# Edge-phase gating moved from the Vector engine to the Scalar engine, with a new gate semaphore between them

A Trainium2 kernel in raw Bass, reviewed for correctness before it was run.

## The reference

~~~python
import numpy as np
import jax
import jax.numpy as jnp
def _softmax(x, axis=-1):
    return jax.nn.softmax(x, axis=axis)
def _gelu(x):
    return jax.nn.gelu(x, approximate=True)
def _silu(x):
    return jax.nn.silu(x)
def _sigmoid(x):
    return jax.nn.sigmoid(x)
def _layernorm(x, axis=-1, eps=1e-05):
    m = jnp.mean(x, axis=axis, keepdims=True)
    v = jnp.var(x, axis=axis, keepdims=True)
    return (x - m) / jnp.sqrt(v + eps)
def _scatter_add(tgt, idx, src, axis=0):
    return tgt.at[idx].add(src)
def _segment_sum(src, seg, n):
    return jax.ops.segment_sum(src, seg, n)
kernel_name = 'mk_gnn_resnorm_d2_gnn_r8_e47116'
def setup_inputs(seed: int=0):
    np.random.seed(seed)
    _w = jnp.asarray
    def _rec_inputs():
        import jax
        import jax.numpy as jnp
        _gk = jax.random.key(seed)
        x = -0.0001006 + 1 * jax.random.normal(jax.random.fold_in(_gk, 1), (6250, 96), jnp.float32)
        src = jax.random.randint(jax.random.fold_in(_gk, 2), (100000,), 0, 6250, jnp.int32)
        dst = jax.random.randint(jax.random.fold_in(_gk, 3), (100000,), 0, 6250, jnp.int32)
        _o = jnp.argsort(dst, stable=True)
        src = src[_o]
        dst = dst[_o]
        edge_attr_32 = 0.000196303 + 1.00016 * jax.random.normal(jax.random.fold_in(_gk, 11), (100000, 32), jnp.float32)
        edge_weight = jax.random.uniform(jax.random.fold_in(_gk, 13), (100000,), jnp.float32, 0.0, 1)
        return (x, src, dst, edge_attr_32, edge_weight)
    x, src, dst, edge_attr_32, edge_weight = _rec_inputs()
    def _L0_gnn_setup():
        import jax, jax.numpy as jnp
        import numpy as np
        N, E = (6250, 100000)
        ND, ED = (96, 32)
        def _gelu(x):
            return jax.nn.gelu(x, approximate=False)
        key = jax.random.key(seed)
        ks = jax.random.split(key, 16)
        s = lambda fan_in: 1.0 / np.sqrt(fan_in)
        inp = {'x': jax.random.normal(ks[0], (N, ND), jnp.float32), 'edge_index': jax.random.randint(ks[1], (2, E), 0, N, jnp.int32), 'edge_attr': jax.random.normal(ks[2], (E, ED), jnp.float32), 'mW1': jax.random.uniform(ks[3], (ND + ED, ND), jnp.float32, -s(ND + ED), s(ND + ED)), 'mb1': jnp.zeros((ND,), jnp.float32), 'mW2': jax.random.uniform(ks[4], (ND, ND), jnp.float32, -s(ND), s(ND)), 'mb2': jnp.zeros((ND,), jnp.float32), 'gW1': jax.random.uniform(ks[5], (ND + ED, ND), jnp.float32, -s(ND + ED), s(ND + ED)), 'gb1': jnp.zeros((ND,), jnp.float32), 'gW2': jax.random.uniform(ks[6], (ND, 1), jnp.float32, -s(ND), s(ND)), 'gb2': jnp.zeros((1,), jnp.float32), 'uW1': jax.random.uniform(ks[7], (2 * ND, ND), jnp.float32, -s(2 * ND), s(2 * ND)), 'ub1': jnp.zeros((ND,), jnp.float32), 'uW2': jax.random.uniform(ks[8], (ND, ND), jnp.float32, -s(ND), s(ND)), 'ub2': jnp.zeros((ND,), jnp.float32), 'ln_g': jnp.ones((ND,), jnp.float32), 'ln_b': jnp.zeros((ND,), jnp.float32)}
        return inp
    _L0_gnn_all = _L0_gnn_setup()
    _L0_gnn_in = {k: v for k, v in _L0_gnn_all.items() if k in ('mW1', 'mb1', 'mW2', 'mb2', 'gW1', 'gb1', 'gW2', 'gb2', 'uW1', 'ub1', 'uW2', 'ub2', 'ln_g', 'ln_b')}
    del _L0_gnn_all
    def _L1_gnn_setup():
        import jax, jax.numpy as jnp
        import numpy as np
        N_NODES = 6250
        N_EDGES = 100000
        D_IN = 96
        D_OUT = 96
        key = jax.random.key(seed)
        k1, k2, k3 = jax.random.split(key, 3)
        x = jax.random.normal(k1, (N_NODES, D_IN), dtype=jnp.float32)
        edge_index = jax.random.randint(k2, (2, N_EDGES), 0, N_NODES, dtype=jnp.int64)
        edge_weight = jnp.ones((N_EDGES,), dtype=jnp.float32)
        W = jax.random.normal(k3, (D_IN, D_OUT), dtype=jnp.float32) * (1.0 / np.sqrt(D_IN))
        b = jnp.zeros((D_OUT,), dtype=jnp.float32)
        return {'x': x, 'edge_index': edge_index, 'edge_weight': edge_weight, 'W': W, 'b': b}
    _L1_gnn_all = _L1_gnn_setup()
    _L1_gnn_in = {k: v for k, v in _L1_gnn_all.items() if k in ('W', 'b')}
    del _L1_gnn_all
    return {'x': x, 'src': src, 'dst': dst, 'edge_attr_32': edge_attr_32, 'edge_weight': edge_weight, 'L0_gnn_mW1': _L0_gnn_in['mW1'], 'L0_gnn_mb1': _L0_gnn_in['mb1'], 'L0_gnn_mW2': _L0_gnn_in['mW2'], 'L0_gnn_mb2': _L0_gnn_in['mb2'], 'L0_gnn_gW1': _L0_gnn_in['gW1'], 'L0_gnn_gb1': _L0_gnn_in['gb1'], 'L0_gnn_gW2': _L0_gnn_in['gW2'], 'L0_gnn_gb2': _L0_gnn_in['gb2'], 'L0_gnn_uW1': _L0_gnn_in['uW1'], 'L0_gnn_ub1': _L0_gnn_in['ub1'], 'L0_gnn_uW2': _L0_gnn_in['uW2'], 'L0_gnn_ub2': _L0_gnn_in['ub2'], 'L0_gnn_ln_g': _L0_gnn_in['ln_g'], 'L0_gnn_ln_b': _L0_gnn_in['ln_b'], 'L1_gnn_W': _L1_gnn_in['W'], 'L1_gnn_b': _L1_gnn_in['b']}
def reference(x, src, dst, edge_attr_32, edge_weight, L0_gnn_mW1, L0_gnn_mb1, L0_gnn_mW2, L0_gnn_mb2, L0_gnn_gW1, L0_gnn_gb1, L0_gnn_gW2, L0_gnn_gb2, L0_gnn_uW1, L0_gnn_ub1, L0_gnn_uW2, L0_gnn_ub2, L0_gnn_ln_g, L0_gnn_ln_b, L1_gnn_W, L1_gnn_b):
    import jax
    import jax.numpy as jnp
    def _L0_gnn_ref(x, edge_index, edge_attr, mW1, mb1, mW2, mb2, gW1, gb1, gW2, gb2, uW1, ub1, uW2, ub2, ln_g, ln_b):
        import jax, jax.numpy as jnp
        import numpy as np
        N, E = (6250, 100000)
        ND, ED = (96, 32)
        def _gelu(x):
            return jax.nn.gelu(x, approximate=False)
        src, dst = (edge_index[0], edge_index[1])
        edge_input = jnp.concatenate([x[src], edge_attr], axis=-1)
        messages = _gelu(edge_input @ mW1 + mb1) @ mW2 + mb2
        gates = jax.nn.sigmoid(_gelu(edge_input @ gW1 + gb1) @ gW2 + gb2)
        aggregated = jax.ops.segment_sum(messages * gates, dst, num_segments=x.shape[0])
        combined = jnp.concatenate([x, aggregated], axis=-1)
        update = _gelu(combined @ uW1 + ub1) @ uW2 + ub2
        h = x + update
        mu = jnp.mean(h, axis=-1, keepdims=True)
        var = jnp.mean(jnp.square(h - mu), axis=-1, keepdims=True)
        return (h - mu) * jax.lax.rsqrt(var + 1e-05) * ln_g + ln_b
    def _L1_gnn_ref(x, edge_index, edge_weight, W, b):
        import jax, jax.numpy as jnp
        import numpy as np
        N_NODES = 6250
        N_EDGES = 100000
        D_IN = 96
        D_OUT = 96
        N = x.shape[0]
        row, col = (edge_index[0], edge_index[1])
        loop = jnp.arange(N, dtype=edge_index.dtype)
        row = jnp.concatenate([row, loop])
        col = jnp.concatenate([col, loop])
        ew = jnp.concatenate([edge_weight, jnp.ones((N,), dtype=edge_weight.dtype)])
        deg = jax.ops.segment_sum(ew, col, num_segments=N)
        dinv = jnp.where(deg > 0, jax.lax.rsqrt(deg), 0.0)
        norm = dinv[row] * ew * dinv[col]
        h = x @ W
        msg = h[row] * norm[:, None]
        out = jax.ops.segment_sum(msg, col, num_segments=N)
        return out + b
    edge_index = jnp.stack([src, dst])
    x = _layernorm(x + _L0_gnn_ref(x, edge_index, edge_attr_32, L0_gnn_mW1, L0_gnn_mb1, L0_gnn_mW2, L0_gnn_mb2, L0_gnn_gW1, L0_gnn_gb1, L0_gnn_gW2, L0_gnn_gb2, L0_gnn_uW1, L0_gnn_ub1, L0_gnn_uW2, L0_gnn_ub2, L0_gnn_ln_g, L0_gnn_ln_b), axis=-1)
    x = _layernorm(x + _L1_gnn_ref(x, edge_index, edge_weight, L1_gnn_W, L1_gnn_b), axis=-1)
    return x
_drawn_inputs = setup_inputs
def setup_inputs(seed=0):
    import zlib
    import numpy as np
    out = dict(_drawn_inputs(seed))
    spreads = {'L0_gnn_mb1': (0.0, 0.428),
     'L0_gnn_mb2': (0.0, 0.1),
     'L0_gnn_gb1': (0.0, 2.0),
     'L0_gnn_ub1': (0.0, 0.314),
     'L0_gnn_ub2': (0.0, 0.1),
     'L0_gnn_ln_g': (1.0, 0.2),
     'L0_gnn_ln_b': (0.0, 0.1),
     'L1_gnn_b': (0.0, 0.1)}
    factors = {'edge_attr_32': 3.863, 'L0_gnn_gW1': 8.0, 'L0_gnn_gW2': 8.0}
    for name, (base, spread) in spreads.items():
        noise = np.random.default_rng([zlib.crc32(name.encode()), seed]).standard_normal(out[name].shape)
        drawn = base * np.exp(spread * noise) if base else spread * noise
        out[name] = jnp.asarray(drawn.astype(out[name].dtype))
    for name, factor in factors.items():
        out[name] = (out[name] * factor).astype(out[name].dtype)
    return out
~~~

## The kernel before

This version passed the check below.

Parts that the change does not touch are left out, as marked.

~~~python
import concourse.bass as bass
from concourse import mybir
from contextlib import ExitStack
P = 128
N, E = 6250, 100000
ND, ED = 96, 32
TG = 8
GE = TG * P
TURNS = -(-E // (2 * GE))
NG = 2 * TURNS
NT = NG * TG
NB = -(-N // P)
NP = NB * P
W = 72
NW = -(-NP // W)
AW = NP + 2 * W
VC = ND + 2
HC = 2 * ND
SLOTS = 8
ROUNDS = NG // SLOTS
LEFT = NG % SLOTS
LAG = 2
LAST = 4
REST = NT - -(-E // P)
WD = 10
HH = -(-NB // 2)
HW = HH * WD
TW = TG * WD
EARLY = (3, 5, 7, 9)
RUNS = ((0, 1), (10, 1), (12, 7), (20, 3), (24, 1), (26, 1), (28, 1), (30, 1), (32, 1), (34, 1), (36, 1),
# ... lines 31 to 33 left out
DENSE = [g for first, n in RUNS for g in range(first, first + n)]
PAIRS = (1, 1) + 22 * (2,) + (1, 1)
NTURN = len(PAIRS)
BUFFER = (0, 2, 1)
NU = len(BUFFER)
UNITS = [sorted(range(sum(PAIRS[0:q]), sum(PAIRS[0:q + 1])), key=lambda d: BUFFER[d % NU]) for q in range(NTURN)]
NE = len(EARLY)
DONE_B = 39
LATE_B = NB - DONE_B
LATE_C = LATE_B * WD
GATHERED = list(EARLY) + [g for g in range(NG) if g not in DENSE and g not in EARLY]
CELL_AT = 2
BATCHES = NG - CELL_AT
MADE = 4
TWOS = MADE // 2 * BATCHES
READY = 2
SPILLS = [len(range(r, TWOS, READY)) for r in range(READY)]
CELLS = 2 * HW
EARLY_IN = {1: (0, 1), 3: (2, 3)}
EARLY_TURN = list(EARLY_IN)
TAKES = (0, 1, 4) + 21 * (2,) + (1, 2)
HOTS = 6
TURN_AFTER, PLACE_AFTER, SUMS_AFTER = (5, 3), (11, 7), 32
MAX_TURN = 6
TAIL = 3
LATE_TILES = 2
WCH = 26
CHUNK = 7
CHUNKS = NB // CHUNK
CHUNK_AT = [max(1, 2 * CHUNK * c - 2) for c in range(CHUNKS)]
EPS = 1e-5
ROOT_SEED = float(0x5F3759DF)
# ... lines 66 to 90 left out
def gnn_kernel(nc, t, out):
    fp32, i32, bf16 = mybir.dt.float32, mybir.dt.int32, mybir.dt.bfloat16
    ALU = mybir.AluOpType
    ACT = mybir.ActivationFunctionType
    AX = mybir.AxisListType.X
    ds = bass.ds
    x1s_table = nc.dram_tensor("x1s_table", [NP, ND], fp32, kind="Internal").ap()
    x1s_early = nc.dram_tensor("x1s_early", [(DONE_B + 1) * P, ND], fp32, kind="Internal").ap()
    b_table = nc.dram_tensor("b_table", [len(DENSE) * P, TG * CELLS], fp32, kind="Internal").ap()
    ctx = ExitStack()
    with ctx:
        def sb(name, shape, dt=fp32):
            return ctx.enter_context(nc.sbuf_tensor(name, shape, dt))
        def sem(name):
            return ctx.enter_context(nc.semaphore(name))
# ... lines 106 to 108 left out
        RING = 2 * MADE
        CELLS_AT = RING * 3 * P // 2
        READY_AT = CELLS_AT + RING * CELLS // 2
        EARLY_B = 2 * TG * LATE_C
        EARLY_LOW = EARLY_B + 2 * LATE_B * TW
        PAST_EARLY = EARLY_LOW + 2 * TG * P
# ... lines 115 to 143 left out
        UNIT = TG * CELLS
        EDGES = 2 * (GE + TG * HC + TG * VC)
# ... lines 146 to 162 left out
        feat = [edges_1[:, GE * u:GE * (u + 1)] for u in range(2)]
        hid = [edges_1[:, HID0 + TG * HC * u:HID0 + TG * HC * (u + 1)].rearrange("p (k c) -> p k c", k=TG) for u in range(2)]
        vals = [edges_1[:, VALS0 + TG * VC * u:VALS0 + TG * VC * (u + 1)].rearrange("p (k c) -> p k c", k=TG) for u in range(2)]
        unit_b = [large[:, UNIT * i:UNIT * (i + 1)] for i in BUFFER]
        stored_b = large[:, 0:NU * UNIT].rearrange("p (u h k x) -> p u h k x", u=NU, h=2, k=TG)
# ... lines 168 to 177 left out
        logit = [sb(f"logit{u}", [P, TG]) for u in range(2)]
        squash = [sb(f"squash{u}", [P, TG]) for u in range(2)]
        prod = sb("prod", [P, TG, ND])
        hot_ring = hot + [prod[:, :, 0:W]] + [a[:, 0:TG * W].rearrange("p (k w) -> p k w", k=TG)
# ... lines 182 to 194 left out
        w_part = sb("w_part", [P, NT, 3], bf16)
        far_rel = sb("far_rel", [P, TG])
        far_hot = shared[:, 3520:3520 + TG * W].rearrange("p (k w) -> p k w", k=TG)
        agg_t = sb("agg_t", [ND, 2 * P])
        h = sb("h", [P, LAST, ND])
        h_g = sb("h_g", [P, LAST, ND])
        h2 = sb("h2", [P, LAST, ND])
        h2_c = sb("h2_c", [P, LAST, ND])
        spare_g, spare_2, spare_c = [a[0:TW, :, :].rearrange("p m c -> p (m c)") for a in (h_g, h2, h2_c)]
        sum_rows = spare_g[:, 0:2 * ND]
        hot_node = spare_g[:, 2 * ND:2 * (ND + W)].rearrange("p (m w) -> p m w", m=2)
        early_rows = spare_2[:, 0:NE * ND].rearrange("p (e c) -> p e c", e=NE)
        early_node = spare_c[:, 0:NE * W].rearrange("p (e w) -> p e w", e=NE)
        xs = sb("xs", [P, ND])
        stats = sb("stats", [P, LAST + 2, 6])
        mv = sb("mv", [P, LAST + 2, 2])
        rin = sb("rin", [P, 2 * LAST + 2])
        root = sb("root", [P, 2 * LAST + 2])
        step = sb("step", [P, 2 * LAST + 2])
        deg = sb("deg", [P, LAST])
        def psum(name):
            return ctx.enter_context(nc.psum_tensor(name, [P, 512], fp32))
        def psum_pair(name):
            return ctx.enter_context(nc.psum_tensor(name, [P, 2, 512], fp32))
        ps_pair = [psum_pair("ps_xt"), psum_pair("ps_hid")]
        ps_xt, ps_hid = [[pair[:, k, :] for k in range(2)] for pair in ps_pair]
        XT, HID = range(2)
        ps_win = psum("ps_win")
        ps_fix = psum("ps_fix")
        ps_bt = psum("ps_bt")
        ps_bn = psum("ps_bn")
        places_ps = ps_fix[:, 0:HW]
        gw2_ps = ps_fix[:, HW:HW + ND]
        gate_ps = [ps_fix[:, HW + ND + TG * u:HW + ND + TG * (u + 1)] for u in range(2)]
        tile_low_ps = [bank[:, 0:NT // 2] for bank in (ps_bt, ps_win)]
        node_ps = ps_bt[0:TW, NT // 2:NT // 2 + NG]
        weight_ps = ps_fix[:, HW:HW + TG * WCH]
        s_win_in = sem("s_win_in")
        s_dst = sem("s_dst")
        s_w1 = sem("s_w1")
        s_wts = sem("s_wts")
        s_nodes = [sem(f"s_nodes{c}") for c in range(CHUNKS)]
        s_const = sem("s_const")
        s_fill = sem("s_fill")
        s_chain = sem("s_chain")
        s_spread = sem("s_spread")
        s_bcast = sem("s_bcast")
        s_steer = sem("s_steer")
        s_spread8 = sem("s_spread8")
        s_bcast8 = sem("s_bcast8")
        s_bias = sem("s_bias")
        s_idx = [sem(f"s_idx{m}") for m in range(2)]
        s_edge = [sem(f"s_edge{u}") for u in range(2)]
        s_rows = [sem(f"s_rows{v}") for v in range(SLOTS)]
        s_xt = sem("s_xt")
        s_feat = sem("s_feat")
        s_pre = sem("s_pre")
        s_gelu = sem("s_gelu")
        s_logit = sem("s_logit")
        s_squash = sem("s_squash")
        s_vals = sem("s_vals")
        s_win = sem("s_win")
        s_acc = sem("s_acc")
        s_far_hot = sem("s_far_hot")
        s_far_win = sem("s_far_win")
        s_wsum = sem("s_wsum")
        s_agg = sem("s_agg")
        s_aggc = sem("s_aggc")
        s_upre = sem("s_upre")
        s_ugelu = sem("s_ugelu")
        s_upd = sem("s_upd")
        s_updr = sem("s_updr")
        s_xs = sem("s_xs")
        s_xst = sem("s_xst")
        s_xstc = sem("s_xstc")
        s_xsw = sem("s_xsw")
        s_rows2 = [sem(f"s_rows2{v}") for v in range(SLOTS)]
        s_hot2 = sem("s_hot2")
        s_win2 = [sem(f"s_win2{u}") for u in range(2)]
        s_acc2 = sem("s_acc2")
        s_win3 = sem("s_win3")
        s_hot_n = sem("s_hot_n")
        s_zero = sem("s_zero")
        s_zeroed = sem("s_zeroed")
        s_early = sem("s_early")
        s_rows_last = sem("s_rows_last")
        s_early_hot = sem("s_early_hot")
        s_early_cells = sem("s_early_cells")
        s_early_out = sem("s_early_out")
        s_early_sums = sem("s_early_sums")
        s_early_rows = sem("s_early_rows")
        s_early_node = sem("s_early_node")
        s_tile_hot = sem("s_tile_hot")
        s_tile_cells = sem("s_tile_cells")
        s_tile_out = sem("s_tile_out")
# ... lines 290 to 303 left out
        def at(eng, place):
            return place if isinstance(place, int) else eng.snap(place)
        def nodes_landed(eng, b, n, every):
            if isinstance(b, int):
                for c in range(CHUNKS):
                    if (every and b == 0) or (not every and CHUNK * c in range(b, b + n)):
                        eng.wait_ge(s_nodes[c], 48)
        def wait(eng, s, count):
            if not isinstance(count, int) or count > 0:
                eng.wait_ge(s, count)
        def run(eng, step1, step2, end1, usual2, even=None, odd=None, block1_a=None, block1_b=None, close1=None, finish1=None,
# ... lines 315 to 318 left out
            def general(step, first, block_a, block_b, close, finish):
# ... lines 320 to 324 left out
                for v in range(LEFT):
                    step(ROUNDS, v, False, None)
                if close is not None:
                    close()
                block_a(0)
                with eng.Fori(1, NB) as b:
                    block_a(b)
                    if block_b is not None:
                        block_b(b - 1)
                if block_b is not None:
                    block_b(NB - 1)
                if finish is not None:
                    finish()
            step1(0, 0, True, None)
# ... lines 339 to 368 left out
        WTS = [(w1[:, 0:ND], t["mW1"]), (w1[:, ND:HC], t["gW1"]),
# ... lines 370 to 382 left out
        def _(sp):
# ... lines 384 to 402 left out
            def load(d, h):
                if d < len(DENSE):
                    half = slice(TG * HW * h, TG * HW * (h + 1))
                    sp.dma_start(unit_b[d % NU][:, half], b_table[P * d:P * (d + 1), half]).then_inc(s_loaded[d % NU][h], 16)
            def outputs(q):
                for first, n, ready, _ in PARTS:
# ... lines 409 to 527 left out
        def _(pe):
# ... lines 529 to 535 left out
            def window(g, u, easy, lhs, rws, acc_sem, win_sem, far_hot_sem, far_win_sem):
# ... lines 537 to 544 left out
                with pe.If(more > 0):
                    done = pe.value_load(steer[0:1, ds(2 * NG + g, 1)], min_val=0, max_val=NW * NG)
                    with pe.Fori(1, more + 1) as w:
                        pe.wait_ge(far_hot_sem, done + w)
                        for k in range(TG):
                            mm = nc.tensor.matmul(ps_win[0:rws, 0:W], lhs[:, k, :], far_hot[:, k, :],
                                                  start=(k == 0), stop=(k == TG - 1))
                        mm.then_inc(far_win_sem, 1)
            def window1(g, u, easy):
                pe.wait_ge(s_vals, g + 1)
                window(g, u, easy, vals[u], VC, s_acc, s_win, s_far_hot, s_far_win)
            def transposes(k, v):
# ... lines 557 to 562 left out
            def step1(k, v, easy, b):
# ... lines 564 to 575 left out
                for half in range(2):
                    if half == 0:
# ... lines 578 to 583 left out
                        pe.wait_ge(s_feat, g + 1)
                    wait(pe, s_gelu, 2 * g + half)
                    for j in range(2):
                        nc.tensor.matmul(ps_hid[j][:, 0:2 * HC], ones_b[:, :], flat(b1_split[:, :, :]), start=True, stop=False)
# ... lines 588 to 759 left out
            def gathered_of(turn):
                for col, g in enumerate(turn):
                    if g not in DENSE:
                        gathered_sums(GATHERED.index(g), PLACE[g], col)
            def usual2():
# ... lines 765 to 783 left out
                turn_over(NTURN - 1)
                place_sums(NTURN - 1)
                gathered_sums(len(GATHERED) - 1, PLACE[GATHERED[-1]], len(TURNS2[-1]) - 1)
                outputs(NTURN - 1)
            run(pe, step1, step2, end1, usual2, even=LAG + 6, odd=LAG, block1_a=block1a, block1_b=lambda b: block1b(b, False),
                close1=close1, block2_a=block2)
        @block.scalar
        def _(act):
            def copy_rows(g, u):
                act.wait_ge(s_xt, g + 1)
                nc.scalar.activation(feat[u][0:ND, :].rearrange("p (m c) -> p m c", m=2), ps_pair[0][0:ND, :, :], ACT.Copy).then_inc(s_feat, 1)
            def step1(k, v, easy, b):
                g, u = SLOTS * k + v, v % 2
                if isinstance(g, int) and g == 0:
                    copy_rows(0, 0)
                wait(act, s_vals, g - 1)
                beside = spaced([] if b is None else [None, lambda: block1b(b)] if u == 0 else
                                [lambda: copy_sums(b, 1), None, lambda: upd_gelu(b, 1)])
                building = easy and g >= CELL_AT
                n = g - CELL_AT if building else None
                if building:
                    two_copy(2 * n, XT)
                for half in range(2):
                    act.wait_ge(s_pre, 2 * g + half + 1)
                    nc.scalar.activation(flat(hid[u][:, 4 * half:4 * half + 4, :]).rearrange("p (j c) -> p j c", j=2),
                                         ps_pair[1][:, :, 0:2 * HC], ACT.Gelu).then_inc(s_gelu, 1)
                    if half == 0 and not (isinstance(g, int) and g == NG - 1):
                        copy_rows(g + 1, 1 - u)
                    if half == (0 if isinstance(g, int) and g == NG - 1 else u) and not (isinstance(g, int) and g == 0):
                        squash1(g - 1, 1 - u)
                    for also in beside[2 * half:2 * half + 2]:
                        if also is not None:
                            also()
                if building:
                    two_copy(2 * n + 1, HID)
                if not (isinstance(g, int) and g >= NG - 2):
                    act.dma_start(feat[u][ND:P, :], edge_view[:, ds(g + 2, 1), :].rearrange("p o c -> p (o c)")).then_inc(s_edge[u], 16)
            def squash1(g, u):
                act.wait_ge(s_logit, g + 1)
                nc.scalar.activation(squash[u][:, :], logit[u][:, :], ACT.Tanh, bias=half_gb2[:, :], scale=0.5).then_inc(s_squash, 1)
            def copy_sums(b, n):
                wait(act, s_upd, b)
                act.wait_ge(s_agg, b + n)
                nc.scalar.activation(agg_t[:, 0:P * n], ps_bt[0:ND, 0:P * n], ACT.Copy).then_inc(s_aggc, n)
                nc.scalar.activation(upd_t[ND:VC, 0:P * n], acc1[ND:VC, ds(P * b, P * n)], ACT.Copy).then_inc(s_wsum, n)
            def upd_gelu(b, n):
                act.wait_ge(s_upre, b + n)
                nc.scalar.activation(upd_t[0:ND, 0:P * n], ps_bt[0:ND, P * n:2 * P * n], ACT.Gelu).then_inc(s_ugelu, n)
            def block1a(b):
                copy_sums(b, 1)
                upd_gelu(b, 1)
            def two_copy(i, pair):
                act.wait_ge(s_tile_cells, i + 1)
                if i == 0:
                    act.wait_ge(s_zeroed, 16)
                wait(act, s_stored[i % READY], 16 * (i // READY))
                nc.scalar.activation(ready_b[i % READY].rearrange("p (h m x) -> p m h x", h=2, m=2),
                                     ps_pair[pair][:, :, 0:CELLS].rearrange("p m (h x) -> p m h x", h=2), ACT.Copy).then_inc(s_tile_out, 1)
            def close1():
                squash1(NG - 1, 1)
            def end1():
                squash1(NG - 1, 1)
                copy_sums(NB - 2, 2)
                upd_gelu(NB - 2, 2)
                for b in (NB - 2 * LAST, NB - LAST):
                    for m in range(0, LAST, 2):
                        act.wait_ge(s_xs, b + m + 1)
                        act.dma_start(x1s_view[:, b + m, :], x_nat[:, b + m, :]).then_inc(s_xsw, 16)
                    act.wait_ge(s_xst, b + LAST)
                    nc.scalar.activation(acc1[0:ND, P * b:P * (b + LAST)], ps_bt[0:ND, 0:P * LAST], ACT.Copy).then_inc(s_xstc, LAST)
            def block1b(b, easy=True):
                b = at(act, b)
                act.wait_ge(s_xs, b + 1)
                act.dma_start(x1s_view[:, ds(b, 1), :], x_nat[:, ds(b, 1), :] if easy else xs[:, :].rearrange("p (o c) -> p o c", o=1)).then_inc(s_xsw, 16)
                act.wait_ge(s_xst, b + 1)
                nc.scalar.activation(acc1[0:ND, ds(P * b, P)], ps_bt[0:ND, 2 * P:3 * P], ACT.Copy).then_inc(s_xstc, 1)
            def step2(k, v, easy, b):
                pass
            def block2(b, added, n=1):
                act.wait_ge(s_acc2, added)
                wait(act, s_fin, b)
                nc.scalar.activation(agg_t[:, 0:P * n], acc1[0:ND, ds(P * b, P * n)], ACT.Copy).then_inc(s_sum2, n)
            def block2b(b):
                b = at(act, b)
                act.wait_ge(s_y, b + 1)
                act.dma_start(out_view[:, ds(b, 1), :], y[:, 0:1, :]).then_inc(s_out, 16)
            def last_outputs():
                for m in range(1, TAIL, 2):
                    act.wait_ge(s_y, NB - TAIL + m + 1)
                    act.dma_start(out_view[:, NB - TAIL + m, :], h[:, m, :]).then_inc(s_out, 16)
            def turned(q):
                act.wait_ge(s_turned, q + 1)
                wait(act, s_win3, PLACE[TURNS2[q - 1][-1]] + 1 if q else 0)
                n = ND * len(UNITS[q])
                nc.scalar.activation(sum_rows[:, 0:n], ps_bt[0:TW, 0:n], ACT.Copy).then_inc(s_rowsumc, 1)
            def dense2(q):
                if q > 0:
                    turned(q - 1)
                act.wait_ge(s_rowsum, q + 1)
                nc.scalar.activation(sum_cols[:, 0:TW * len(UNITS[q])], raw_sums(q), ACT.Copy).then_inc(s_raw, 1)
            def early_part(es):
                for e in es:
                    act.wait_ge(s_early_cells, 2 * e + 2)
                    wait(act, s_early_sums, e - 1)
                    for m in range(2):
                        half = ps_hid[m][:, 0:TG // 2 * LATE_C].rearrange("p (k c j) -> p c k j", k=TG // 2, j=WD)
                        made = early_b[e % 2].rearrange("p (c m k j) -> p c m k j", m=2, k=TG // 2, j=WD)[:, :, m, :, :]
                        done = nc.scalar.activation(made, half, ACT.Copy)
                    done.then_inc(s_early_out, 1)
                act.wait_ge(s_early_sums, es[-1] + 1)
                nc.scalar.activation(early_rows[:, es[0]:es[-1] + 1, :],
                                     ps_hid[0][0:TW, 0:2 * ND].rearrange("p (e c) -> p e c", c=ND),
                                     ACT.Copy).then_inc(s_early_rows, 1)
            def usual2():
                for q in range(NTURN):
# ... lines 899 to 907 left out
        def _(dve):
# ... lines 909 to 935 left out
            nc.vector.tensor_copy(uw2[:, ND:ND + 1], ident[0:VC + 1, VC - 1:VC]).then_inc(s_fill, 1)
            nc.vector.tensor_reduce(over[:, :], lies[:, :], AX, ALU.add)
            link(nc.vector.tensor_tensor(chosen[:, :], chosen[:, :], ident[0:NG, 0:NG], ALU.mult))
            nc.vector.tensor_reduce(is_dense[:, :], chosen[:, :], AX, ALU.add)
            nc.vector.tensor_copy(places_ps, iota_i[:, :])
            nc.vector.tensor_copy(due[:, :], due_i[:, :])
# ... lines 942 to 948 left out
            nc.vector.scalar_tensor_tensor(spread[:, 3 * NG:3 * NG + 1], over[:, :], is_dense[:, :], spread[:, 3 * NG:3 * NG + 1],
                                           ALU.mult, ALU.add)
            nc.vector.tensor_scalar(spread[:, 2 * NG:3 * NG], before[0:NG, :], extra[:, :], None, ALU.mult).then_inc(s_spread, 1)
            nc.vector.tensor_tensor(spread8[:, :, :], ident[0:NG, 0:NG].rearrange("p (g o) -> p g o", o=1).to_broadcast([NG, NG, TG]),
                                    lo8[:, :].rearrange("p (o k) -> p o k", o=1).to_broadcast([NG, NG, TG]), ALU.mult)
            nc.vector.scalar_tensor_tensor(node8[:, :, :], lo8[:, :].rearrange("p (k o) -> p k o", o=1).to_broadcast([NG, TG, WD]),
                                           lo[:, :], places_ps[0:NG, 0:WD].rearrange("p (o w) -> p o w", o=1).to_broadcast([NG, TG, WD]),
                                           ALU.subtract, ALU.add).then_inc(s_spread8, 1)
            dve.wait_ge(s_bcast, 1)
            nc.vector.tensor_copy(steer[0:1, :], ps_bn[0:1, 0:3 * NG + 1])
# ... lines 959 to 978 left out
            nc.vector.tensor_copy(gw2_ps, gw2[:, :])
            link(nc.vector.tensor_scalar(half_gb2[:, :], gb2[:, :], 0.5, None, ALU.mult))
            nc.vector.memset(step[:, 1:2], 0.0).then_inc(s_steer, 1)
            nc.vector.memset(acc1[:, :], 0.0)
            def column(ap):
                return ap.rearrange("p (k o) -> p k o", o=1)
            dve.wait_ge(s_idx[0], 16)
# ... lines 986 to 1000 left out
            nc.vector.tensor_copy(src_early[:, :].rearrange("p (e k) -> p e k", k=TG), of_early(low8))
            nc.vector.scalar_tensor_tensor(cell[:, :, 0:1], column(high8), float(WD), column(rel8), ALU.mult, ALU.add)
            for k in range(3):
                nc.vector.drain()
                nc.vector.tensor_copy(w_part[:, :, k:k + 1], column(w_rest))
                if k < 2:
                    nc.vector.drain()
                    nc.vector.tensor_copy(column(w_hi), w_part[:, :, k:k + 1])
                    nc.vector.drain()
                    nc.vector.tensor_tensor(w_rest, w_rest, w_hi, ALU.subtract)
            nc.vector.tensor_scalar(cell[:, :, 1:2], cell[:, :, 0:1], float(-HW), None, ALU.add)
            nc.vector.tensor_scalar(cell_early[:, :].rearrange("p (e k) -> p e k", k=TG),
                                    of_early(cell[:, :, 0:1].rearrange("p t o -> p (t o)")), float(-DONE_B * WD), None, ALU.add).then_inc(s_bcast8, 1)
            def over_window(ap):
                return ap.rearrange("p (k o) -> p k o", o=1).to_broadcast([P, TG, W])
            def one_hot(place, rel):
                return nc.vector.tensor_tensor(
                    place[:, :, :], over_window(rel),
                    places_ps[:, 0:W].rearrange("p (o w) -> p o w", o=1).to_broadcast([P, TG, W]), ALU.is_equal)
            def weigh_hot(place, g, easy):
                if easy:
                    by = weight_ps[:, TG * (g % WCH):TG * (g % WCH + 1)]
                else:
                    by = weight[:, ds(TG * g, TG)]
                return nc.vector.tensor_tensor(place[:, :, :], place[:, :, :], over_window(by), ALU.mult)
            def take_window(acc, rws, g, u, easy, win_sem, win_count, acc_sem, far_hot_sem, far_win_sem, weigh):
                first_node = dve.value_load(steer[0:1, ds(g, 1)], min_val=0, max_val=NP - 1)
                nc.vector.drain()
                dve.wait_ge(win_sem, win_count)
                added = nc.vector.tensor_tensor(acc[0:rws, ds(first_node, W)], acc[0:rws, ds(first_node, W)],
                                                ps_win[0:rws, 0:W], ALU.add)
                if easy:
                    added.then_inc(acc_sem, 1)
                    return
                more = dve.value_load(steer[0:1, ds(NG + g, 1)], min_val=0, max_val=NW - 1)
                with dve.If(more > 0):
                    done = dve.value_load(steer[0:1, ds(2 * NG + g, 1)], min_val=0, max_val=NW * NG)
                    with dve.Fori(1, more + 1) as w:
                        nc.vector.drain()
                        nc.vector.tensor_scalar(far_rel[:, :], dst_rel[:, ds(TG * g, TG)], win_off[:, ds(w, 1)], None,
                                                ALU.subtract)
                        nc.vector.drain()
                        if weigh:
                            one_hot(far_hot, far_rel[:, :])
                            nc.vector.drain()
                            weigh_hot(far_hot, g, False).then_inc(far_hot_sem, 1)
                        else:
                            one_hot(far_hot, far_rel[:, :]).then_inc(far_hot_sem, 1)
                        dve.wait_ge(far_win_sem, done + w)
                        node = nc.s_assert_within(dve.snap(first_node + w * W), 0, AW - W)
                        nc.vector.tensor_tensor(acc[0:rws, ds(node, W)], acc[0:rws, ds(node, W)],
                                                ps_win[0:rws, 0:W], ALU.add)
                nc.vector.drain()
                nc.vector.memset(far_rel[:, 0:1], 0.0).then_inc(acc_sem, 1)
            def rsqrt(n):
                v, r, s = rin[:, 0:n], root[:, 0:n], step[:, 0:n]
                nc.vector.drain()
                nc.vector.tensor_scalar(r.bitcast(i32), v.bitcast(i32), -0.5, ROOT_SEED, ALU.mult, ALU.add)
                for _ in range(3):
                    nc.vector.drain()
                    nc.vector.scalar_tensor_tensor(s, r, -0.5, r, ALU.mult, ALU.mult)
                    nc.vector.drain()
                    nc.vector.tensor_tensor(s, s, v, ALU.mult)
                    nc.vector.drain()
                    nc.vector.scalar_tensor_tensor(r, s, 1.5, r, ALU.add, ALU.mult)
                nc.vector.drain()
            def window1(g, u, easy):
                take_window(acc1, VC, g, u, easy, s_win, g + 1, s_acc, s_far_hot, s_far_win, False)
            def gate1(g, u):
                dve.wait_ge(s_squash, g + 1)
                nc.vector.tensor_scalar(gate_ps[u], squash[u][:, :], 0.5, 0.5, ALU.mult, ALU.add)
                nc.vector.drain()
                nc.vector.tensor_copy(vals[u][:, :, ND:ND + 1], column(gate_ps[u]))
                nc.vector.tensor_tensor(vals[u][:, :, 0:ND], hid[u][:, :, 0:ND],
                                        column(gate_ps[u]).to_broadcast([P, TG, ND]), ALU.mult).then_inc(s_vals, 1)
            def step1(k, v, easy, b):
                g, u = SLOTS * k + v, v % 2
                if u == 0 and not (isinstance(g, int) and g == 0):
                    gate1(g - 1, 1)
                if not (isinstance(g, int) and g < 2):
                    window1(g - 2, u, easy)
                one_hot(hot[u], dst_rel[:, ds(TG * g, TG)])
                nc.vector.tensor_tensor(vals[u][:, :, ND + 1:VC], column(weight[:, ds(TG * g, TG)]),
                                        column(places_ps[:, 0:1]).to_broadcast([P, TG, 1]), ALU.add)
                if u == 1:
                    gate1(g - 1, 0)
                if b is not None:
                    pair1(b)
                if easy and g + 1 == CELL_AT:
                    tile_hots(0)
                dve.wait_ge(s_gelu, 2 * g + 2)
                nc.vector.tensor_tensor(prod[:, :, :], hid[u][:, :, ND:HC],
                                        gw2_ps.rearrange("p (o c) -> p o c", o=1).to_broadcast([P, TG, ND]), ALU.mult)
                nc.vector.drain()
                nc.vector.tensor_reduce(logit[u][:, :], prod[:, :, :], AX, ALU.add).then_inc(s_logit, 1)
                if easy and CELL_AT < g + 2 < NG:
                    tile_hots(g + 2 - CELL_AT)
            def place_hots(g, ks, place):
                shape = [P, 2 * len(ks), HW]
                cells = cell[:, TG * g + ks[0]:TG * g + ks[-1] + 1, :].rearrange("p k (h o) -> p (k h) o", o=1)
                return nc.vector.tensor_tensor(place, cells.to_broadcast(shape),
                                               places_ps.rearrange("p (o w) -> p o w", o=1).to_broadcast(shape), ALU.is_equal)
            def hots(g, ks, low, place):
                t0 = TG * g
                wide = places_ps[:, 0:P].rearrange("p (o c) -> p o c", o=1).to_broadcast([P, 3, P])
                for i, k in enumerate(ks):
                    nc.vector.scalar_tensor_tensor(low[:, i, :, :], wide, src_low[:, t0 + k:t0 + k + 1],
                                                   column(w_part[:, t0 + k, :]).to_broadcast([P, 3, P]), ALU.is_equal, ALU.mult)
                return place_hots(g, ks, place)
            def early_hots(e, m):
# ... lines 1111 to 1113 left out
                for k in ks:
                    nc.vector.tensor_scalar(early_low[e % 2][:, k, :], places_ps[:, 0:P], src_early[:, TG * e + k:TG * e + k + 1],
                                            weight[:, t0 + k:t0 + k + 1], ALU.is_equal, ALU.mult)
                shape = [P, TG // 2, LATE_C]
                nc.vector.tensor_tensor(early_place[e % 2][:, ks[0]:ks[-1] + 1, :], column(cell_early[:, TG * e + ks[0]:TG * e + ks[-1] + 1]).to_broadcast(shape),
                                        places_ps[:, 0:LATE_C].rearrange("p (o w) -> p o w", o=1).to_broadcast(shape),
                                        ALU.is_equal).then_inc(s_early_hot, 1)
            def early_nodes():
# ... lines 1122 to 1142 left out
            def block1_sums(firsts, seconds, easy):
# ... lines 1144 to 1148 left out
                if n_a:
                    these = ds(firsts[0], n_a)
                    nodes_landed(dve, firsts[0], n_a, not easy)
                    dve.wait_ge(s_upd, firsts[-1] + 1)
                    slot = (firsts[0] - (NB - LAST)) % LAST if easy else 0
                    sums = ps_bn[:, VC * slot:VC * (slot + n_a)].rearrange("p (m c) -> p m c", c=VC)
                    nc.vector.tensor_tensor(h[:, 0:n_a, :], x_nat[:, these, :], sums[:, :, 0:ND], ALU.add)
                    nc.vector.tensor_scalar(column(deg[:, 0:n_a]), sums[:, :, ND:ND + 1], 1.0, 0.0, ALU.add, ALU.is_gt)
                    nc.vector.tensor_scalar(column(rin[:, n:n + n_a]), sums[:, :, ND:ND + 1], 1.0, 1e-30, ALU.add,
                                            ALU.max).then_inc(s_updr, n_a)
                    nc.vector.tensor_tensor(x1b[:, these, :], x_nat[:, these, :],
                                            ln_b[:, :].rearrange("p (o c) -> p o c", o=1).to_broadcast([P, n_a, ND]), ALU.add)
                nc.vector.drain()
                for m in range(n_a):
# ... lines 1163 to 1172 left out
            def block1_rows(firsts, seconds, easy):
# ... lines 1174 to 1176 left out
                for m, b in enumerate(seconds):
# ... lines 1178 to 1181 left out
                    nc.vector.tensor_scalar(row(x_nat, b) if easy else xs[:, :], h2_c[:, m, :], root_b, dinv[:, ds(b, 1)], ALU.mult,
                                            ALU.mult).then_inc(s_xs, 1)
                for m, b in enumerate(seconds):
                    root_b = root[:, n_a + m:n_a + m + 1]
# ... lines 1186 to 1232 left out
            def usual2():
                dve.wait_ge(s_zeroed, 16)
                for q, turn in enumerate(TURNS2):
# ... lines 1236 to 1261 left out
                    for col, g in enumerate(turn):
# ... lines 1263 to 1271 left out
                        sums = last_sums() if g == GATHERED[-1] else ps_win[0:ND, W * col:W * (col + 1)]
                        nc.vector.tensor_tensor(acc1[0:ND, ds(node, W)], acc1[0:ND, ds(node, W)], sums, ALU.add).then_inc(s_acc2, 1)
                for b, n, ready, _ in PARTS:
                    if ready == NTURN - 1:
# ... lines 1276 to 1279 left out
            def block2_sum(blocks):
                n = len(blocks)
                nc.vector.drain()
                for m, b in enumerate(blocks):
                    if m == 0:
                        dve.wait_ge(s_fin, blocks[-1] + 1)
                    nc.vector.scalar_tensor_tensor(h[:, m, :], ps_bn[:, VC * m:VC * m + ND], dinv[:, ds(b, 1)],
                                                   x1b[:, ds(b, 1), :].rearrange("p o c -> p (o c)"),
                                                   ALU.mult, ALU.add).then_inc(s_finr, 1)
            def block2_norm(blocks):
                n = len(blocks)
# ... lines 1291 to 1303 left out
                for m in range(n):
                    nc.vector.tensor_scalar(made[:, m, :], h[:, m, :], mv[:, m, 0:1], root[:, m:m + 1], ALU.subtract,
                                            ALU.mult).then_inc(s_y, 1)
            run(dve, step1, step2, end1, usual2, even=LAG + 1, block1_a=lambda b: block1a(b, False), close1=close1, finish1=finish1,
                block2_a=lambda b: block2([b]), close2=close2)
N_CONST = 8
IDX_FIRST = 2 * TG
def kernel(**inputs):
# ... lines 1312 to 1316 left out
    EPAD = NT * P
# ... lines 1318 to 1344 left out
    t = {k[3:]: nc.dram_tensor(k, v.shape, mb.dt.from_np(v.dtype), kind="ExternalInput").ap() for k, v in arrays.items()}
    out = nc.dram_tensor("out_nodes", (NP, ND), mb.dt.float32, kind="ExternalOutput").ap()
# ... lines 1347 to 1350 left out
~~~

## The change

The edge phase multiplies each edge's hidden row by its sigmoid gate before the window matmul. The Vector engine did that as one broadcast multiply per group. It now only turns the tanh into the gate, writes it into the gate column of `vals[u]` and raises `s_gate`. The Scalar engine then scales the eight tiles of the group with `Copy` activations whose per-partition scale is that column, and raises `s_vals`. This takes one broadcast multiply per group off the busy Vector engine and drops the `gate_ps` staging in PSUM along with its drain.

~~~diff
--- before.py
+++ after.py
@@ -224,9 +224,8 @@
         ps_bt = psum("ps_bt")
         ps_bn = psum("ps_bn")
         places_ps = ps_fix[:, 0:HW]
         gw2_ps = ps_fix[:, HW:HW + ND]
-        gate_ps = [ps_fix[:, HW + ND + TG * u:HW + ND + TG * (u + 1)] for u in range(2)]
         tile_low_ps = [bank[:, 0:NT // 2] for bank in (ps_bt, ps_win)]
         node_ps = ps_bt[0:TW, NT // 2:NT // 2 + NG]
         weight_ps = ps_fix[:, HW:HW + TG * WCH]
         s_win_in = sem("s_win_in")
@@ -252,8 +251,9 @@
         s_gelu = sem("s_gelu")
         s_logit = sem("s_logit")
         s_squash = sem("s_squash")
         s_vals = sem("s_vals")
+        s_gate = sem("s_gate")
         s_win = sem("s_win")
         s_acc = sem("s_acc")
         s_far_hot = sem("s_far_hot")
         s_far_win = sem("s_far_win")
@@ -813,15 +813,22 @@
                         squash1(g - 1, 1 - u)
                     for also in beside[2 * half:2 * half + 2]:
                         if also is not None:
                             also()
+                    if half == u and not (isinstance(g, int) and g == 0):
+                        gated(g - 1, 1 - u)
                 if building:
                     two_copy(2 * n + 1, HID)
                 if not (isinstance(g, int) and g >= NG - 2):
                     act.dma_start(feat[u][ND:P, :], edge_view[:, ds(g + 2, 1), :].rearrange("p o c -> p (o c)")).then_inc(s_edge[u], 16)
             def squash1(g, u):
                 act.wait_ge(s_logit, g + 1)
                 nc.scalar.activation(squash[u][:, :], logit[u][:, :], ACT.Tanh, bias=half_gb2[:, :], scale=0.5).then_inc(s_squash, 1)
+            def gated(g, u):
+                act.wait_ge(s_gate, g + 1)
+                for k in range(TG):
+                    done = nc.scalar.activation(vals[u][:, k, 0:ND], hid[u][:, k, 0:ND], ACT.Copy, scale=vals[u][:, k, ND:ND + 1])
+                done.then_inc(s_vals, 1)
             def copy_sums(b, n):
                 wait(act, s_upd, b)
                 act.wait_ge(s_agg, b + n)
                 nc.scalar.activation(agg_t[:, 0:P * n], ps_bt[0:ND, 0:P * n], ACT.Copy).then_inc(s_aggc, n)
@@ -840,10 +847,12 @@
                 nc.scalar.activation(ready_b[i % READY].rearrange("p (h m x) -> p m h x", h=2, m=2),
                                      ps_pair[pair][:, :, 0:CELLS].rearrange("p m (h x) -> p m h x", h=2), ACT.Copy).then_inc(s_tile_out, 1)
             def close1():
                 squash1(NG - 1, 1)
+                gated(NG - 1, 1)
             def end1():
                 squash1(NG - 1, 1)
+                gated(NG - 1, 1)
                 copy_sums(NB - 2, 2)
                 upd_gelu(NB - 2, 2)
                 for b in (NB - 2 * LAST, NB - LAST):
                     for m in range(0, LAST, 2):
@@ -1067,13 +1076,9 @@
             def window1(g, u, easy):
                 take_window(acc1, VC, g, u, easy, s_win, g + 1, s_acc, s_far_hot, s_far_win, False)
             def gate1(g, u):
                 dve.wait_ge(s_squash, g + 1)
-                nc.vector.tensor_scalar(gate_ps[u], squash[u][:, :], 0.5, 0.5, ALU.mult, ALU.add)
-                nc.vector.drain()
-                nc.vector.tensor_copy(vals[u][:, :, ND:ND + 1], column(gate_ps[u]))
-                nc.vector.tensor_tensor(vals[u][:, :, 0:ND], hid[u][:, :, 0:ND],
-                                        column(gate_ps[u]).to_broadcast([P, TG, ND]), ALU.mult).then_inc(s_vals, 1)
+                nc.vector.tensor_scalar(vals[u][:, :, ND:ND + 1], column(squash[u][:, :]), 0.5, 0.5, ALU.mult, ALU.add).then_inc(s_gate, 1)
             def step1(k, v, easy, b):
                 g, u = SLOTS * k + v, v % 2
                 if u == 0 and not (isinstance(g, int) and g == 0):
                     gate1(g - 1, 1)
~~~

## The check

The check is the build for the chip, then a run in the instruction-level simulator with its race detector on. The run must end, and the outputs must be finite and agree with the reference within bounds. The ways it can end:

A. it passes
B. a data race: two accesses to the same memory (SBUF, PSUM or DRAM) that nothing orders, a PSUM bank conflict among them
C. a semaphore race: a wait that different increments can meet, or an increment or clear that is not ordered with a wait and can change what the wait sees
D. deadlock or hang: instructions wait on each other for ever, whether the build finds the cycle, the simulator stops, or the run times out
E. NaN or inf turns up in an output or on the way
F. wrong values: finite, but they differ from the reference by more than the check allows
G. a read of memory that was never written or still holds another tile's data, or an access out of bounds
H. the build refuses the kernel: no space, an operand or instruction that the hardware rules do not allow, or a check of the builder such as low-precision accumulation
I. the chip stops the program with an error

## The review, before the run

**Counts.** `s_gate` rises once per `gate1`, and `s_vals` once per `gated`, on the last of eight activations.
- ACT step g calls `gated(g - 1, 1 - u)` exactly once, at `half == u`, for g = 1..97. `end1` or `close1` adds group 97, so both semaphores reach NG = 98.
- At g = NG-1, `squash1` runs in half 0 and `gated` in half 1, because u = 1. That is still one call.
- Each semaphore has a single incrementing engine.

**hid[u].**
- `gated(g-1)` reads what ACT's own Gelu wrote in step g-1. DVE waits for `s_gelu` 2g before `prod`, then raises `s_logit`. `squash1` waits for that, so Gelu's completion is known.
- Overwrite: step g+1 opens with `wait(act, s_vals, g - 1)`, which there means a count of g. That is the increment of `gated(g-1)`. Waiting on its own semaphore proves ACT's reads finished.
- DVE's read of columns ND:HC finishes before `s_logit`, which is earlier still.

**vals[u].** Column ND+1 and `hot[u]` are written in DVE step g, and the drain before `tensor_reduce` follows them. Column ND is written in step g+1 under `s_gate`. ACT writes columns 0:ND after `s_gate`, and PE reads after `s_vals`. For reuse, DVE's `window1(g-2)` waits for `s_win` g-1 before it touches `vals[u]` again. That `s_win` follows PE's read, which follows `gated(g-2)`. ACT's next write to the buffer follows a later `s_gate`, so it inherits the same order.

**squash[u].** `squash1(g+2)` needs `s_logit` g+3, which DVE raises after `gate1(g)`.

**Removed drain.** `take_window` still drains in every step from g = 2. At g = 1 there is no window, but `gate1(0)` waits for `s_squash`, which follows the reduction of `prod`. Neither `prod` nor `acc1` depended on the lost drain.

**Deadlock.** ACT now waits for DVE in the middle of a step.
- Even g: `gate1(g-1)` is DVE's first act. DVE must first finish `tile_hots` batch n+1 (n = g-2), which reuses the slots of batch n-1. ACT's earlier `two_copy(2n-1)` already waited for `s_tile_cells` 2n.
- Odd g: DVE first needs PE's window g-2, which needs `s_vals` g-1. ACT raised that in step g-1.
- Work from `beside`, such as `block1b` or `upd_gelu`, can stand between `squash1` and `gated`. It waits for PE work of the same step. PE should need only `s_vals` g-1 there, since DVE takes window g-2 in step g.

**Least trusted place.** It is step NG-1. The tanh comes in half 0, but the multiply comes after `s_pre` 2·NG. If PE's omitted code ran window NG-2 before the half-1 matmuls, the two would wait on each other. The visible two-group lag makes that unlikely.

**Memory reuse after the phase.** If `hid` or `vals` space is reused later, ACT is a new reader. DVE passes `s_win` NG before the final accumulation, and that already implies `gated(NG-1)`. A release through `s_vals` is also at least as strong as before.

**Operands.** The output and input are [P, 96] slices, and the scale is a [P, 1] column. `edges_1` appears to be fp32, though its declaration is omitted. The Trainium skill ("ScalarE: Activation LUTs") gives `func(scale * in + bias)` with the scale allowed as a per-partition pointer. It also says copy is in every table set, so Gelu and Tanh are not disturbed.

**PSUM.** `gated` touches no PSUM, and `gate1` no longer does. No visible line still names `gate_ps`.

**Numerics.** The same fp32 product and the same gate 0.5·tanh+0.5 are computed.

**General path.** `gated` uses the same dynamic count form as `squash1`, and `close1` closes the last group.

Chances: A 80%, B 5%, C 1%, D 7%, E 1%, F 2%, G 1%, H 3%, I 0%.

Forecast: A

## The result

The version passed the check. It also gave the right result on a Trainium2 chip.

## An earlier try

An earlier version of this change deadlocked:

~~~text
DeadlockException: Deadlock detected!
simulate(): machine quiescent with 6 timeline(s) still parked — deadlock:
  core 0 I-1138: parked on SemWait { wait: SyncWait { sync_type: semaphore, id: 132, ant_name: Some("s_xt"), wait_mode: sem_ge_imm, wait_value: Some(4), wait_reg: None }, receive_overhead_ns: 8 }
  core 0 I-17835: parked on SemWait { wait: SyncWait { sync_type: semaphore, id: 138, ant_name: Some("s_vals"), wait_mode: sem_ge_imm, wait_value: Some(1), wait_reg: None }, receive_overhead_ns: 4 }
  core 0 I-20981: parked on SemWait { wait: SyncWait { sync_type: semaphore, id: 137, ant_name: Some("s_squash"), wait_mode: sem_ge_imm, wait_value: Some(2), wait_reg: None }, receive_overhead_ns: 7 }
  core 0 I-20983: parked on DeviceAcquire { device: Engine { engine: DVE, component: WAIT_STAGE }, role: OTHER, parts: DeviceParts { mask: 65535, mode: 0 } }
  core 0 I-7103: parked on SemWait { wait: SyncWait { sync_type: semaphore, id: 181, ant_name: Some("s_tile_out"), wait_mode: sem_ge_imm, wait_value: Some(1), wait_reg: None }, receive_overhead_ns: 12 }
[cut]
~~~

From that version to this one:

~~~diff
--- before.py
+++ after.py
@@ -808,22 +808,22 @@
                     nc.scalar.activation(flat(hid[u][:, 4 * half:4 * half + 4, :]).rearrange("p (j c) -> p j c", j=2),
                                          ps_pair[1][:, :, 0:2 * HC], ACT.Gelu).then_inc(s_gelu, 1)
                     if half == 0 and not (isinstance(g, int) and g == NG - 1):
                         copy_rows(g + 1, 1 - u)
                     if half == (0 if isinstance(g, int) and g == NG - 1 else u) and not (isinstance(g, int) and g == 0):
                         squash1(g - 1, 1 - u)
                     for also in beside[2 * half:2 * half + 2]:
                         if also is not None:
                             also()
+                    if half == u and not (isinstance(g, int) and g == 0):
+                        gated(g - 1, 1 - u)
                 if building:
                     two_copy(2 * n + 1, HID)
-                    if half == u and not (isinstance(g, int) and g == 0):
-                        gated(g - 1, 1 - u)
                 if not (isinstance(g, int) and g >= NG - 2):
                     act.dma_start(feat[u][ND:P, :], edge_view[:, ds(g + 2, 1), :].rearrange("p o c -> p (o c)")).then_inc(s_edge[u], 16)
             def squash1(g, u):
                 act.wait_ge(s_logit, g + 1)
                 nc.scalar.activation(squash[u][:, :], logit[u][:, :], ACT.Tanh, bias=half_gb2[:, :], scale=0.5).then_inc(s_squash, 1)
             def gated(g, u):
                 act.wait_ge(s_gate, g + 1)
                 for k in range(TG):
                     done = nc.scalar.activation(vals[u][:, k, 0:ND], hid[u][:, k, 0:ND], ACT.Copy, scale=vals[u][:, k, ND:ND + 1])
~~~

## Why

In the code shown, the change makes the Scalar engine the only engine that raises `s_vals`. That engine also waits on it, at the head of each step from step 2 on: `wait(act, s_vals, g - 1)`. The count of `gated` calls therefore decides whether the phase moves at all, and the earlier try shows this.

**The earlier try.** There the call sat after the `half` loop, inside `if building:`. Two things follow from the code.
- After the loop `half` is 1, so `half == u` held only for odd g.
- `building` needs `g >= CELL_AT`, which is 2, so steps 0 and 1 emitted no call.

At g = 2, u is 0, so there was still no call. The first call emitted was `gated(2, 0)` in step 3. In the Scalar engine's order, the wait at the head of step 2 needs `s_vals` 1, and the first increment stands behind it in the same stream. The engine waited for itself.

The printed waits fit this.
- `s_vals` 1 is the Scalar wait of step 2, and also the wait in the Tensor engine's `window1` for group 0. The text does not name the engine.
- `s_squash` 2 is `gate1(1, 1)` at the head of the Vector engine's step 2. Its holder, `squash1(1, 1)`, comes in Scalar step 2, after the blocked wait.
- `s_tile_out` 1 needs `two_copy(0, XT)`, also in Scalar step 2 after that wait.

**The count now.** The call is inside the loop, under `if half == u`, outside `if building:`. Even g calls it at half 0 and odd g at half 1. That is one call for each g from 1 to 97, and `end1` or `close1` adds group 97, so `s_vals` reaches 98. Step g waits for g - 1, which is the increment of `gated(g - 2, u)` in step g - 1, earlier in the same stream.

**Order inside a step.** `gated` waits for `s_gate`, which the Vector engine raises only after `s_squash`. `squash1` stands before `gated` in the same half, or in half 0 of the last step, where `gated` stands in half 1. With the two swapped in code, the Scalar engine would wait for `s_gate` g while the Vector engine waited for `s_squash` g (not run).

**Reuse of `hid`.** `gated(g - 1, 1 - u)` reads the buffer that the Gelu of step g + 1 overwrites. The head of step g + 1 waits for `s_vals` g, which is that call's increment, attached to the last of its eight activations.

**Reuse of `vals`.** From group 2 on, the Vector engine writes columns ND and ND + 1 for group g only after `window1(g - 2, u, easy)` has waited for `s_win` g - 1. The Scalar engine's write of columns 0:ND waits for `s_gate` g + 1, so it comes later still. The Tensor engine reads after `pe.wait_ge(s_vals, g + 1)`, which covers both writers. With `s_gate` left out, the activations could read the scale column before it was written (not run).

**Numbers.** The gate is still 0.5·tanh + 0.5, and `Copy` with `scale=vals[u][:, k, ND:ND + 1]` gives the same product. The outputs agreed with the reference.

**Not settled.** Most of the Tensor engine's step body is left out, so the order that lets half 1 of the last step run before that step's gating cannot be read here. The holder behind the `s_xt` 4 wait and the sixth parked timeline are not visible either. The result of the passing run does not tell whether the general path was executed.

## On a chip

The right result on a Trainium2 chip confirms the values there for the inputs that were run, including the per-partition scale on eight `Copy` activations per group. The Trainium skill, "ScalarE: Activation LUTs", states that a function missing from the active table set writes wrong values without a fault, and that copy is in every set. Whether the change saves time rests on nothing shown.

## The review in hindsight

The forecast was right. The step that decided it was the count: the review found that step g "calls `gated(g - 1, 1 - u)` exactly once, at `half == u`, for g = 1..97", and then added the closing call for group 97. The earlier try failed in exactly that property. Its call depended on `building` and on a `half` left over from the loop, so groups 0 and 1 never raised `s_vals`.

The review also tied the Scalar engine's wait on its own semaphore at the head of step g + 1 to one increment: "That is the increment of `gated(g-1)`". It did so for the reuse of `hid`; since that call is in step g, the same count shows that the increment stands earlier in the stream, which is the second half of the argument.

One place is thin. The general path got a single sentence, "`gated` uses the same dynamic count form as `squash1`", without walking a symbolic g through the two conditions. They do not drop the call for it: the `isinstance` test does not exclude a symbolic g, and `half == u` uses the Python value of `v`. The loop header that has to keep a symbolic g from being 0 is left out.

## What to carry to other kernels

When work moves to an engine that already waits on a semaphore which it alone will now raise, list that engine's waits and increments in code order, trip by trip, and check that each wait's count is reached earlier in the stream. Read the first few trips separately, because conditions such as a warm-up threshold can drop the first increments. Check the indentation of a call that tests a loop variable: after the loop the variable keeps its last value, and in the earlier try that left out every even trip.
